# First hand-synchronised five-layer gated graph network: folded gate weights, split-precision matmuls and a pipeline across all five engines

A Trainium2 kernel in raw Bass, reviewed for correctness before it was run.

## The reference

~~~python
import numpy as np
import jax
import jax.numpy as jnp
def _softmax(x, axis=-1):
    return jax.nn.softmax(x, axis=axis)
def _gelu(x):
    return jax.nn.gelu(x, approximate=True)
def _silu(x):
    return jax.nn.silu(x)
def _sigmoid(x):
    return jax.nn.sigmoid(x)
def _layernorm(x, axis=-1, eps=1e-05):
    m = jnp.mean(x, axis=axis, keepdims=True)
    v = jnp.var(x, axis=axis, keepdims=True)
    return (x - m) / jnp.sqrt(v + eps)
def _scatter_add(tgt, idx, src, axis=0):
    return tgt.at[idx].add(src)
def _segment_sum(src, seg, n):
    return jax.ops.segment_sum(src, seg, n)
kernel_name = 'mk_adj_preln_d1_adj_r2_c4dc38'
def setup_inputs(seed: int=0):
    np.random.seed(seed)
    _w = jnp.asarray
    def _rec_inputs():
        import jax
        import jax.numpy as jnp
        _gk = jax.random.key(seed)
        x = 7.22e-05 + 1 * jax.random.normal(jax.random.fold_in(_gk, 1), (64, 128, 128), jnp.float32)
        _w = (1.0 + jnp.arange(128, dtype=jnp.float32)) ** (-0.5)
        _w = _w / _w.mean()
        _pij = jnp.clip(0.0625 * _w[:, None] * _w[None, :], 0.0, 1.0)
        _a = jax.random.uniform(jax.random.fold_in(_gk, 2), (64, 128, 128)) < _pij
        _af = _a.astype(jnp.float32)
        adj = _af
        _nm = jnp.ones((64, 128), dtype=bool)
        nodemask = jnp.where(_nm, 1.0, 0.0).astype(jnp.float32)
        return (x, adj, nodemask)
    x, adj, nodemask = _rec_inputs()
    def _L0_gnn_setup():
        import jax, jax.numpy as jnp
        import numpy as np
        B, N, D, C, L = (64, 256, 128, 128, 5)
        EDGE_P = 0.02
        def _gru_cell(m, h, w_ih, w_hh, b_ih, b_hh):
            gi = m @ w_ih.T + b_ih
            gh = h @ w_hh.T + b_hh
            i_r, i_z, i_n = jnp.split(gi, 3, axis=-1)
            h_r, h_z, h_n = jnp.split(gh, 3, axis=-1)
            r = jax.nn.sigmoid(i_r + h_r)
            z = jax.nn.sigmoid(i_z + h_z)
            n = jnp.tanh(i_n + r * h_n)
            return (1.0 - z) * n + z * h
        key = jax.random.key(seed)
        ks = jax.random.split(key, 8)
        x = jax.random.normal(ks[0], (B, N, D), dtype=jnp.float32)
        adj = (jax.random.uniform(ks[1], (B, N, N)) < EDGE_P).astype(jnp.float32)
        mask = jnp.ones((B, N), dtype=jnp.float32)
        s = 1.0 / np.sqrt(C).astype(np.float32)
        weight = jax.random.uniform(ks[2], (L, C, C), minval=-s, maxval=s, dtype=jnp.float32)
        w_ih = jax.random.uniform(ks[3], (3 * C, C), minval=-s, maxval=s, dtype=jnp.float32)
        w_hh = jax.random.uniform(ks[4], (3 * C, C), minval=-s, maxval=s, dtype=jnp.float32)
        b_ih = jax.random.uniform(ks[5], (3 * C,), minval=-s, maxval=s, dtype=jnp.float32)
        b_hh = jax.random.uniform(ks[6], (3 * C,), minval=-s, maxval=s, dtype=jnp.float32)
        return dict(x=x, adj=adj, mask=mask, weight=weight, w_ih=w_ih, w_hh=w_hh, b_ih=b_ih, b_hh=b_hh)
    _L0_gnn_all = _L0_gnn_setup()
    _L0_gnn_in = {k: v for k, v in _L0_gnn_all.items() if k in ('weight', 'w_ih', 'w_hh', 'b_ih', 'b_hh')}
    del _L0_gnn_all
    return {'x': x, 'adj': adj, 'nodemask': nodemask, 'L0_gnn_weight': _L0_gnn_in['weight'], 'L0_gnn_w_ih': _L0_gnn_in['w_ih'], 'L0_gnn_w_hh': _L0_gnn_in['w_hh'], 'L0_gnn_b_ih': _L0_gnn_in['b_ih'], 'L0_gnn_b_hh': _L0_gnn_in['b_hh']}
def reference(x, adj, nodemask, L0_gnn_weight, L0_gnn_w_ih, L0_gnn_w_hh, L0_gnn_b_ih, L0_gnn_b_hh):
    import jax
    import jax.numpy as jnp
    def _L0_gnn_ref(x, adj, mask, weight, w_ih, w_hh, b_ih, b_hh):
        import jax, jax.numpy as jnp
        import numpy as np
        B, N, D, C, L = (64, 256, 128, 128, 5)
        EDGE_P = 0.02
        def _gru_cell(m, h, w_ih, w_hh, b_ih, b_hh):
            gi = m @ w_ih.T + b_ih
            gh = h @ w_hh.T + b_hh
            i_r, i_z, i_n = jnp.split(gi, 3, axis=-1)
            h_r, h_z, h_n = jnp.split(gh, 3, axis=-1)
            r = jax.nn.sigmoid(i_r + h_r)
            z = jax.nn.sigmoid(i_z + h_z)
            n = jnp.tanh(i_n + r * h_n)
            return (1.0 - z) * n + z * h
        A = (adj != 0).astype(x.dtype)
        h = x
        for l in range(weight.shape[0]):
            m = jnp.einsum('bnd,de->bne', h, weight[l])
            agg = jnp.einsum('bij,bid->bjd', A, m)
            h = _gru_cell(agg, h, w_ih, w_hh, b_ih, b_hh)
        return h * mask[..., None]
    h = jnp.maximum(_layernorm(x, axis=-1), 0.0)
    x = x + _L0_gnn_ref(h, adj, nodemask, L0_gnn_weight, L0_gnn_w_ih, L0_gnn_w_hh, L0_gnn_b_ih, L0_gnn_b_hh)
    return x
_drawn_inputs = setup_inputs
def setup_inputs(seed=0):
    import zlib
    import numpy as np
    out = dict(_drawn_inputs(seed))
    spreads = {}
    factors = {}
    for name, (base, spread) in spreads.items():
        noise = np.random.default_rng([zlib.crc32(name.encode()), seed]).standard_normal(out[name].shape)
        drawn = base * np.exp(spread * noise) if base else spread * noise
        out[name] = jnp.asarray(drawn.astype(out[name].dtype))
    for name, factor in factors.items():
        out[name] = (out[name] * factor).astype(out[name].dtype)
    return out
~~~

## The kernel

A first version; none has passed the check yet.

The kernel computes x plus five GRU message-passing layers over relu(layernorm(x)) for 64 graphs, four graphs to a tile and four tiles in flight. Each layer's message weight is folded into the input gates once at the start, so a layer needs only the adjacency product and the gate products. The large matmuls take their operands as high and low parts, in float32r or fp16, to keep near-fp32 accuracy. All five engines run a software pipeline ordered by explicit semaphores, and the prologue interleaves the weight fold with the layernorm and transpose of the first four tiles.

~~~python
from contextlib import ExitStack
import concourse.bass as bass
from concourse import mybir
ALU = mybir.AluOpType
ACT = mybir.ActivationFunctionType
F32 = mybir.dt.float32
F32R = mybir.dt.float32r
F16 = mybir.dt.float16
P = 128
TG = 4
TILE = TG * P
SLOTS = 4
GATES = 3
EPS = 1e-05
def gnn_kernel(nc, x, adj, maskT, fold_lhs, w_ihT, w_hhT, bias_ih, bias_hh, ident, out):
    B = x.shape[0]
    L = fold_lhs.shape[1]
    GROUPS = B // (TG * SLOTS)
    UNITS = L * SLOTS
    CG = GATES * P
    x_t = x.rearrange("(t g) n d -> t n g d", g=TG)
    adj_t = adj.rearrange("(t g) i j -> t i g j", g=TG)
    out_t = out.rearrange("(t g) n d -> t n g d", g=TG)
    with ExitStack() as ctx:
        def sb(name, shape, dt=F32):
            return ctx.enter_context(nc.sbuf_tensor(name, shape, dt))
        def bank(name):
            return ctx.enter_context(nc.psum_tensor(name, [P, TILE], F32))
        def sem(name):
            return ctx.enter_context(nc.semaphore(name))
        x_all = sb("x_all", [P, B * P])
        a_all = sb("a_all", [P, B * P], F16)
        adj_in = sb("adj_in", [P, SLOTS * TILE])
        mask_sb = sb("mask_sb", [P, B])
        ident_sb = sb("ident_sb", [P, P])
        fold_in = sb("fold_in", [P, L, P])
        wih_sb = sb("wih_sb", [P, CG])
        whh_sb = sb("whh_sb", [P, CG])
        u_hi = sb("u_hi", [P, CG], F32R)
        u_lo = sb("u_lo", [P, CG], F32R)
        v_all = sb("v_all", [P, L * 2 * CG], F32R)
        v_cur = sb("v_cur", [P, 2 * CG], F32R)
        b_ih = sb("b_ih", [P, GATES])
        b_hh = sb("b_hh", [P, GATES])
        b_sum = sb("b_sum", [P, GATES])
        b_zneg = sb("b_zneg", [P, 1])
        bn = sb("bn", [P, TG, 6])
        mean_var = sb("mean_var", [P, TG, 2])
        var_eps = sb("var_eps", [P, TG])
        neg_half = sb("neg_half", [P, TG])
        rstd = sb("rstd", [P, TG])
        neg_mean_rstd = sb("neg_mean_rstd", [P, TG])
        h0 = sb("h0", [P, SLOTS * TILE])
        h = sb("h", [P, SLOTS, TILE])
        h_hi = sb("h_hi", [P, SLOTS, TILE], F32R)
        h_lo = sb("h_lo", [P, SLOTS, TILE], F32R)
        nat_hi = sb("nat_hi", [P, SLOTS, TILE], F16)
        nat_lo = sb("nat_lo", [P, SLOTS, TILE], F16)
        s_hi = sb("s_hi", [P, 2, TILE], F32R)
        s_lo = sb("s_lo", [P, 2, TILE], F32R)
        r = sb("r", [P, TILE])
        z = sb("z", [P, TILE])
        one_z = sb("one_z", [P, TILE])
        rhn = sb("rhn", [P, TILE])
        n = sb("n", [P, TILE])
        zh = sb("zh", [P, TILE])
        zn = sb("zn", [P, TILE])
        out_sb = sb("out_sb", [P, SLOTS, TILE])
        ps_r, ps_z, ps_hn, ps_in = bank("ps_r"), bank("ps_z"), bank("ps_hn"), bank("ps_in")
        ps_s, ps_t, ps_t0, ps_v = bank("ps_s"), bank("ps_t"), bank("ps_t0"), bank("ps_v")
        x_loaded = [sem(f"x_loaded{s}") for s in range(SLOTS)]
        adj_loaded = [sem(f"adj_loaded{s}") for s in range(SLOTS)]
        stored = [sem(f"stored{s}") for s in range(SLOTS)]
        w_loaded, wih_loaded = sem("w_loaded"), sem("wih_loaded")
        misc_loaded, ident_loaded = sem("misc_loaded"), sem("ident_loaded")
        v_mm, v_hi_done, v_lo_done = sem("v_mm"), sem("v_hi_done"), sem("v_lo_done")
        u_hi_done, u_lo_done = sem("u_hi_done"), sem("u_lo_done")
        bias_done, vcur_done = sem("bias_done"), sem("vcur_done")
        bn_done, aggr_done, rstd_done = sem("bn_done"), sem("aggr_done"), sem("rstd_done")
        var_done, half_set = sem("var_done"), sem("half_set")
        nmr_done, h0_done, a_done = sem("nmr_done"), sem("h0_done"), sem("a_done")
        r_mm, z_mm, in_mm = sem("r_mm"), sem("z_mm"), sem("in_mm")
        s_mm, t_mm, t0_mm = sem("s_mm"), sem("t_mm"), sem("t0_mm")
        h_hi_done, h_lo_done = sem("h_hi_done"), sem("h_lo_done")
        nat_hi_done, nat_lo_done = sem("nat_hi_done"), sem("nat_lo_done")
        s_hi_done, s_lo_done = sem("s_hi_done"), sem("s_lo_done")
        r_done, z_done, one_z_done, n_done = sem("r_done"), sem("z_done"), sem("one_z_done"), sem("n_done")
        rhn_done, npre_done, h_done = sem("rhn_done"), sem("npre_done"), sem("h_done")
        zh_done, zn_done, out_done = sem("zh_done"), sem("zn_done"), sem("out_done")
        def gate(w, k, base=0):
            return w[:, base + k * P:base + (k + 1) * P]
        def graph(tile_ap, q):
            return tile_ap[:, q * P:(q + 1) * P]
        def schedule(eng, first, layer_body, last_body, end):
            first()
            with eng.Fori(0, GROUPS - 1) as g:
                with eng.Fori(0, L - 1) as l:
                    layer_body(g, l, True)
                last_body(g)
            with eng.Fori(0, L - 1) as l:
                layer_body(GROUPS - 1, l, False)
            end(GROUPS - 1)
        block = ctx.enter_context(nc.Block())
        @block.sync
        def _(sp):
            def load_x(t, s):
                sp.dma_start(x_all[:, bass.ds(t * TILE, TILE)].rearrange("p (g d) -> p g d", g=TG),
                             x_t[bass.ds(t, 1)].rearrange("t n g d -> n (t g) d")).then_inc(x_loaded[s], 16)
            def load_adj(t, s):
                sp.dma_start(adj_in[:, s * TILE:(s + 1) * TILE].rearrange("p (g d) -> p g d", g=TG),
                             adj_t[bass.ds(t, 1)].rearrange("t n g d -> n (t g) d")).then_inc(adj_loaded[s], 16)
            load_x(0, 0)
            load_adj(0, 0)
            for s in range(1, SLOTS):
                load_x(s, s)
                load_adj(s, s)
            for s in range(SLOTS):
                sp.wait_ge(a_done, s + 1)
                sp.wait_ge(x_loaded[s], 16)
                load_x(SLOTS + s, s)
                load_adj(SLOTS + s, s)
            def store(g):
                for s in range(SLOTS):
                    sp.wait_ge(out_done, g * SLOTS + s + 1)
                    sp.dma_start(out_t[bass.ds(g * SLOTS + s, 1)].rearrange("t n g d -> n (t g) d"),
                                 out_sb[:, s].rearrange("p (g d) -> p g d", g=TG)).then_inc(stored[s], 16)
            with sp.Fori(0, GROUPS - 2) as g:
                for s in range(SLOTS):
                    sp.wait_ge(a_done, g * SLOTS + (SLOTS + s + 1))
                    sp.wait_ge(x_loaded[s], g * 16 + 32)
                    load_x(g * SLOTS + (2 * SLOTS + s), s)
                    load_adj(g * SLOTS + (2 * SLOTS + s), s)
                store(g)
            for g in range(GROUPS - 2, GROUPS):
                store(g)
            for s in range(SLOTS):
                sp.wait_ge(stored[s], 16 * GROUPS)
        @block.tensor
        def _(pe):
            def transpose(dst, src):
                for q in range(TG):
                    last = nc.tensor.transpose(graph(dst, q), graph(src, q), ident_sb[:])
                return last
            def three(ps, w_hi, w_lo, m_hi, m_lo, start, stop):
                nc.tensor.matmul(ps[:], w_hi, m_hi, start=start, stop=False)
                nc.tensor.matmul(ps[:], w_hi, m_lo, start=False, stop=False)
                return nc.tensor.matmul(ps[:], w_lo, m_hi, start=False, stop=stop)
            def h_products(K, s):
                pe.wait_ge(h_lo_done, K + 1)
                for k, (ps, last) in enumerate(((ps_r, False), (ps_z, False), (ps_hn, True))):
                    three(ps, gate(u_hi, k), gate(u_lo, k), h_hi[:, s], h_lo[:, s], True, last)
            def banks_free(K):
                pe.wait_ge(one_z_done, K)
                pe.wait_ge(rhn_done, K)
            def s_products(K, s):
                pe.wait_ge(s_lo_done, K + 1)
                par = s % 2
                for k, (ps, ready) in enumerate(((ps_r, r_mm), (ps_z, z_mm), (ps_in, in_mm))):
                    three(ps, gate(v_cur, k), gate(v_cur, k, CG), s_hi[:, par], s_lo[:, par],
                          k == 2, True).then_inc(ready, 1)
            def aggregate(K, tile, s):
                pe.wait_ge(nat_lo_done, K + 1)
                for q in range(TG):
                    a_q = a_all[:, bass.ds((tile + s) * TILE + q * P, P)]
                    nc.tensor.matmul(graph(ps_s, q), graph(nat_hi[:, s], q), a_q, start=True, stop=False)
                    last = nc.tensor.matmul(graph(ps_s, q), graph(nat_lo[:, s], q), a_q, start=False, stop=True)
                last.then_inc(s_mm, 1)
            def step(K, j, tile, layer_starts, last_layer, next_unit):
                s = (j + 2) % SLOTS
                banks_free(K)
                h_products(K, s)
                transpose_back(K, j, last_layer)
                if next_unit:
                    pe.wait_ge(s_lo_done, K + 1)
                    aggregate(K + 1, tile, (s + 1) % SLOTS)
                pe.wait_ge(n_done, K)
                if layer_starts is not None:
                    pe.wait_ge(vcur_done, layer_starts)
                s_products(K, s)
            def transpose_back(K, j, last_layer):
                pe.wait_ge(h_done, K - 1)
                pe.wait_ge(nat_lo_done, K + 2)
                transpose(ps_t, h[:, j]).then_inc(t_mm, 1)
                if last_layer is not None:
                    transpose_h0(last_layer, j, K + 2)
            def transpose_h0(group, j, before):
                pe.wait_ge(h0_done, group * SLOTS + j + 1)
                pe.wait_ge(h_lo_done, before)
                transpose(ps_t0, h0[:, j * TILE:(j + 1) * TILE]).then_inc(t0_mm, 1)
            def first():
                pe.wait_ge(wih_loaded, 32)
                for l in range(L):
                    if l >= 2:
                        pe.wait_ge(v_lo_done, l - 1)
                    nc.tensor.matmul((ps_v if l % 2 == 0 else ps_in)[:, 0:CG], fold_in[:, l], wih_sb[:],
                                     start=True, stop=True).then_inc(v_mm, 1)
                pe.wait_ge(ident_loaded, 16)
                for s in range(SLOTS):
                    if s == 0:
                        pe.wait_ge(h0_done, 1)
                        transpose(ps_t0, h0[:, 0:TILE]).then_inc(t0_mm, 1)
                        pe.wait_ge(a_done, 1)
                        aggregate(0, 0, 0)
                    else:
                        transpose_h0(0, s, s)
                pe.wait_ge(u_lo_done, 1)
                pe.wait_ge(v_lo_done, L)
                for K in range(2):
                    if K >= 1:
                        banks_free(K)
                    h_products(K, K)
                    pe.wait_ge(s_lo_done, K + 1)
                    pe.wait_ge(a_done, K + 2)
                    aggregate(K + 1, 0, K + 1)
                    if K == 0:
                        pe.wait_ge(vcur_done, 1)
                    else:
                        pe.wait_ge(n_done, K)
                    s_products(K, K)
            def layer_body(g, l, more):
                K0 = pe.snap(g * UNITS + l * SLOTS + 2)
                tile = pe.snap(g * SLOTS + l * 0)
                pe.wait_ge(a_done, g * SLOTS + SLOTS)
                for j in range(SLOTS):
                    starts = g * L + l + 2 if j == 2 else None
                    step(K0 + j, j, tile, starts, None, True)
            def last_body(g):
                for j in range(SLOTS):
                    K = g * UNITS + (UNITS - SLOTS + 2 + j)
                    if j:
                        pe.wait_ge(a_done, (g + 1) * SLOTS + j)
                    starts = g * L + (L + 1) if j == 2 else None
                    step(K, j, g * SLOTS + (SLOTS if j else 0), starts, g + 1, True)
            def end(g):
                for j in range(SLOTS):
                    K = g * UNITS + UNITS - SLOTS + 2 + j
                    if j < 2:
                        step(K, j, g * SLOTS, None, None, j == 0)
                    else:
                        pe.wait_ge(h_done, K - 1)
                        pe.wait_ge(out_done, g * SLOTS + j)
                        transpose(ps_t, h[:, j]).then_inc(t_mm, 1)
            schedule(pe, first, layer_body, last_body, end)
        @block.scalar
        def _(act):
            def layernorm_apply(count, off, h0_off):
                act.wait_ge(nmr_done, count)
                for q in range(TG):
                    last = nc.scalar.activation(h0[:, bass.ds(h0_off + q * P, P)], x_all[:, bass.ds(off + q * P, P)],
                                                ACT.Relu, bias=neg_mean_rstd[:, q:q + 1], scale=rstd[:, q:q + 1])
                last.then_inc(h0_done, 1)
            def initial_state_high(count, s):
                act.wait_ge(t0_mm, count)
                nc.scalar.copy(h[:, s], ps_t0[:])
                nc.scalar.copy(h_hi[:, s], ps_t0[:]).then_inc(h_hi_done, 1)
                nc.scalar.copy(nat_hi[:, s], h0[:, s * TILE:(s + 1) * TILE]).then_inc(nat_hi_done, 1)
            def s_high(K, par):
                act.wait_ge(s_mm, K + 1)
                nc.scalar.copy(s_hi[:, par], ps_s[:]).then_inc(s_hi_done, 1)
            def gates(K):
                act.wait_ge(r_mm, K + 1)
                nc.scalar.activation(r[:], ps_r[:], ACT.Sigmoid, bias=b_sum[:, 0:1]).then_inc(r_done, 1)
                act.wait_ge(z_mm, K + 1)
            def gate_z(K):
                nc.scalar.activation(z[:], ps_z[:], ACT.Sigmoid, bias=b_sum[:, 1:2]).then_inc(z_done, 1)
            def gate_1z(K):
                nc.scalar.activation(one_z[:], ps_z[:], ACT.Sigmoid, bias=b_zneg[:], scale=-1.0).then_inc(one_z_done, 1)
            def gate_n(K):
                act.wait_ge(npre_done, K + 1)
                nc.scalar.activation(n[:], ps_in[:], ACT.Tanh, bias=b_ih[:, 2:3]).then_inc(n_done, 1)
            def copy_v(K, off):
                act.wait_ge(in_mm, K)
                nc.scalar.copy(v_cur[:], v_all[:, bass.ds(off, 2 * CG)]).then_inc(vcur_done, 1)
            def unit(K, v_off):
                gates(K)
                act.wait_ge(zh_done, K)
                gate_z(K)
                act.wait_ge(zn_done, K)
                gate_1z(K)
                if v_off is not None:
                    copy_v(K + 1, v_off)
                gate_n(K)
            def step(K, j, group, v_off, next_unit, this_unit=True):
                if group is not None:
                    initial_state_high(group * SLOTS + j + 1, j)
                if group is None:
                    act.wait_ge(h_done, K - 1)
                    nc.scalar.copy(h_hi[:, j], h[:, j]).then_inc(h_hi_done, 1)
                    act.wait_ge(t_mm, K - 1)
                    nc.scalar.copy(nat_hi[:, j], ps_t[:]).then_inc(nat_hi_done, 1)
                if next_unit:
                    act.wait_ge(in_mm, K)
                    s_high(K + 1, (j + 3) % 2)
                unit(K, v_off)
            def first():
                act.dma_start(wih_sb[:], w_ihT).then_inc(wih_loaded, 16)
                act.dma_start(fold_in[:], fold_lhs).then_inc(wih_loaded, 16)
                act.dma_start(whh_sb[:], w_hhT).then_inc(w_loaded, 16)
                act.wait_ge(v_mm, 1)
                for l in range(L):
                    act.wait_ge(v_mm, l + 1)
                    nc.scalar.copy(v_all[:, 2 * CG * l:2 * CG * l + CG],
                                   (ps_v if l % 2 == 0 else ps_in)[:, 0:CG]).then_inc(v_hi_done, 1)
                    if l == 0:
                        act.wait_ge(w_loaded, 16)
                        nc.scalar.copy(u_hi[:], whh_sb[:]).then_inc(u_hi_done, 1)
                    if l < SLOTS:
                        layernorm_apply(l + 1, l * TILE, l * TILE)
                        initial_state_high(l + 1, l)
                    if l == 0:
                        s_high(0, 0)
                act.wait_ge(v_lo_done, 1)
                nc.scalar.copy(v_cur[:], v_all[:, 0:2 * CG]).then_inc(vcur_done, 1)
                act.wait_ge(bias_done, 1)
                for K in range(2):
                    s_high(K + 1, (K + 1) % 2)
                    gates(K)
                    if K:
                        act.wait_ge(zh_done, K)
                    gate_z(K)
                    if K:
                        act.wait_ge(zn_done, K)
                    gate_1z(K)
                    gate_n(K)
            def layer_body(g, l, more):
                K0 = act.snap(g * UNITS + l * SLOTS + 2)
                for j in range(SLOTS):
                    step(K0 + j, j, None, (l + 1) * (2 * CG) if j == 1 else None, True)
                    if more and j == 3:
                        layernorm_apply(g * SLOTS + l + (SLOTS + 1), (g * SLOTS + l) * TILE + SLOTS * TILE, l * TILE)
            def last_body(g):
                for j in range(SLOTS):
                    step(g * UNITS + (UNITS - SLOTS + 2 + j), j, g + 1, 0 if j == 1 else None, True)
            def end(g):
                for j in range(2):
                    K = g * UNITS + UNITS - SLOTS + 2 + j
                    if j == 0:
                        act.wait_ge(in_mm, K)
                        s_high(K + 1, (j + 3) % 2)
                    unit(K, None)
            schedule(act, first, layer_body, last_body, end)
        @block.vector
        def _(dve):
            def bn_stats(loaded, off, s_sem):
                dve.wait_ge(s_sem, loaded)
                for q in range(TG):
                    last = nc.vector.bn_stats(bn[:, q], x_all[:, bass.ds(off + q * P, P)])
                last.then_inc(bn_done, 1)
            def bn_aggr(count):
                dve.wait_ge(bn_done, count)
                for q in range(TG):
                    last = nc.vector.bn_aggr(mean_var[:, q], bn[:, q])
                last.then_inc(aggr_done, 1)
            def negative_mean_rstd(count):
                dve.wait_ge(rstd_done, count)
                nc.vector.scalar_tensor_tensor(out=neg_mean_rstd[:], in0=mean_var[:, :, 0], scalar=-1.0, in1=rstd[:],
                                               op0=ALU.mult, op1=ALU.mult).then_inc(nmr_done, 1)
            def adjacency(loaded, off, in_off, s_sem):
                dve.wait_ge(s_sem, loaded)
                nc.vector.tensor_scalar(a_all[:, bass.ds(off, TILE)], adj_in[:, bass.ds(in_off, TILE)], 0.0, None,
                                        ALU.not_equal).then_inc(a_done, 1)
            def low(dst, whole, high, done):
                nc.vector.tensor_tensor(dst, whole, high, ALU.subtract).then_inc(done, 1)
            def initial_state_low(count, s):
                dve.wait_ge(h_hi_done, count)
                low(h_lo[:, s], ps_t0[:], h_hi[:, s], h_lo_done)
                dve.wait_ge(nat_hi_done, count)
                low(nat_lo[:, s], h0[:, s * TILE:(s + 1) * TILE], nat_hi[:, s], nat_lo_done)
            def s_low(K, par):
                dve.wait_ge(s_hi_done, K + 1)
                low(s_lo[:, par], ps_s[:], s_hi[:, par], s_lo_done)
            def new_state(K, s):
                dve.wait_ge(zn_done, K + 1)
                nc.vector.tensor_tensor(h[:, s], zn[:], zh[:], ALU.add).then_inc(h_done, 1)
            def n_input(K):
                dve.wait_ge(r_done, K + 1)
                nc.vector.scalar_tensor_tensor(out=rhn[:], in0=ps_hn[:], scalar=b_hh[:, 2:3], in1=r[:],
                                               op0=ALU.add, op1=ALU.mult).then_inc(rhn_done, 1)
                dve.wait_ge(in_mm, K + 1)
                dve.wait_ge(rhn_done, K + 1)
                nc.vector.tensor_tensor(ps_in[:], ps_in[:], rhn[:], ALU.add).then_inc(npre_done, 1)
            def final(tile, g, j, count):
                dve.wait_ge(t_mm, count)
                dve.wait_ge(stored[j], g * 16)
                for q in range(TG):
                    last = nc.vector.scalar_tensor_tensor(
                        out=graph(out_sb[:, j], q), in0=graph(ps_t, q),
                        scalar=mask_sb[:, bass.ds(tile * TG + (j * TG + q), 1)],
                        in1=x_all[:, bass.ds(tile * TILE + (j * TILE + q * P), P)], op0=ALU.mult, op1=ALU.add)
                last.then_inc(out_done, 1)
            def step(K, j, g, last_layer, next_unit):
                if last_layer:
                    dve.wait_ge(h_hi_done, K + 3)
                    low(h_lo[:, j], ps_t0[:], h_hi[:, j], h_lo_done)
                    final(g * SLOTS, g, j, K - 1)
                    dve.wait_ge(nat_hi_done, K + 3)
                    low(nat_lo[:, j], h0[:, j * TILE:(j + 1) * TILE], nat_hi[:, j], nat_lo_done)
                else:
                    dve.wait_ge(h_hi_done, K + 3)
                    low(h_lo[:, j], h[:, j], h_hi[:, j], h_lo_done)
                    dve.wait_ge(nat_hi_done, K + 3)
                    low(nat_lo[:, j], ps_t[:], nat_hi[:, j], nat_lo_done)
                if next_unit:
                    s_low(K + 1, (j + 3) % 2)
                new_state(K - 1, (j + 1) % SLOTS)
                n_input(K)
            def first():
                dve.wait_ge(misc_loaded, 48)
                nc.vector.tensor_tensor(b_sum[:], b_ih[:], b_hh[:], ALU.add).then_inc(bias_done, 1)
                dve.wait_ge(bias_done, 1)
                nc.vector.tensor_scalar(b_zneg[:], b_sum[:, 1:2], -1.0, None, ALU.mult).then_inc(bias_done, 1)
                for l in range(L):
                    v_hi = v_all[:, 2 * CG * l:2 * CG * l + CG]
                    v_lo = v_all[:, 2 * CG * l + CG:2 * CG * (l + 1)]
                    if l < SLOTS:
                        bn_stats(16, l * TILE, x_loaded[l])
                        if l:
                            dve.wait_ge(nmr_done, l)
                        bn_aggr(l + 1)
                    dve.wait_ge(v_hi_done, l + 1)
                    low(v_lo, (ps_v if l % 2 == 0 else ps_in)[:, 0:CG], v_hi, v_lo_done)
                    if l == 0:
                        dve.wait_ge(u_hi_done, 1)
                        low(u_lo[:], whh_sb[:], u_hi[:], u_lo_done)
                    if l < SLOTS:
                        if l:
                            dve.wait_ge(h0_done, l)
                        negative_mean_rstd(l + 1)
                        adjacency(16, l * TILE, l * TILE, adj_loaded[l])
                        initial_state_low(l + 1, l)
                    if l == 0:
                        s_low(0, 0)
                for K in range(2):
                    s_low(K + 1, (K + 1) % 2)
                    if K:
                        new_state(K - 1, K - 1)
                    n_input(K)
            def layer_body(g, l, more):
                K0 = dve.snap(g * UNITS + l * SLOTS + 2)
                ln_tile = g * SLOTS + l + SLOTS
                if more:
                    ln_off = dve.snap(ln_tile * TILE)
                for j in range(SLOTS):
                    step(K0 + j, j, None, False, True)
                    if more and j == 0:
                        for s in range(SLOTS):
                            dve.wait_ge(x_loaded[s], g * 16 + 32)
                        bn_stats(g * 16 + 32, ln_off, x_loaded[0])
                    if more and j == 1:
                        bn_aggr(ln_tile + 1)
                    if more and j == 2:
                        negative_mean_rstd(ln_tile + 1)
                        for s in range(SLOTS):
                            dve.wait_ge(adj_loaded[s], g * 16 + 32)
                        adjacency(g * 16 + 32, ln_off, l * TILE, adj_loaded[0])
            def last_body(g):
                for j in range(SLOTS):
                    step(g * UNITS + (UNITS - SLOTS + 2 + j), j, g, True, True)
            def end(g):
                for j in range(SLOTS):
                    K = g * UNITS + UNITS - SLOTS + 2 + j
                    final(g * SLOTS, g, j, K - 1)
                    if j == 0:
                        s_low(K + 1, (j + 3) % 2)
                    if j < 3:
                        new_state(K - 1, (j + 1) % SLOTS)
                    if j < 2:
                        n_input(K)
            schedule(dve, first, layer_body, last_body, end)
        @block.gpsimd
        def _(pool):
            def inv_std(count):
                pool.wait_ge(aggr_done, count)
                nc.gpsimd.tensor_scalar(var_eps[:], mean_var[:, :, 1], EPS, None, ALU.add).then_inc(var_done, 1)
                pool.wait_ge(var_done, count)
                nc.gpsimd.tensor_tensor(rstd[:], var_eps[:], neg_half[:], ALU.pow).then_inc(rstd_done, 1)
            def unit(K, s, before=True):
                pool.wait_ge(z_done, K + 1)
                if before:
                    pool.wait_ge(h_done, K)
                nc.gpsimd.tensor_tensor(zh[:], z[:], h[:, s], ALU.mult).then_inc(zh_done, 1)
                pool.wait_ge(n_done, K + 1)
                nc.gpsimd.tensor_tensor(zn[:], one_z[:], n[:], ALU.mult).then_inc(zn_done, 1)
            def first():
                pool.dma_start(b_ih[:], bias_ih).then_inc(misc_loaded, 16)
                pool.dma_start(b_hh[:], bias_hh).then_inc(misc_loaded, 16)
                pool.dma_start(ident_sb[:], ident).then_inc(ident_loaded, 16)
                pool.dma_start(mask_sb[:], maskT).then_inc(misc_loaded, 16)
                nc.gpsimd.memset(neg_half[:], -0.5).then_inc(half_set, 1)
                pool.wait_ge(half_set, 1)
                for s in range(SLOTS):
                    if s:
                        pool.wait_ge(h0_done, s)
                    inv_std(s + 1)
                for K in range(2):
                    unit(K, K, K > 0)
            def layer_body(g, l, more):
                K0 = pool.snap(g * UNITS + l * SLOTS + 2)
                for j in range(SLOTS):
                    if more and j == 2:
                        inv_std(g * SLOTS + l + (SLOTS + 1))
                    unit(K0 + j, (j + 2) % SLOTS)
            def last_body(g):
                for j in range(SLOTS):
                    unit(g * UNITS + (UNITS - SLOTS + 2 + j), (j + 2) % SLOTS)
            def end(g):
                for j in range(2):
                    unit(g * UNITS + UNITS - SLOTS + 2 + j, (j + 2) % SLOTS)
            schedule(pool, first, layer_body, last_body, end)
def kernel(x, adj, nodemask, L0_gnn_weight, L0_gnn_w_ih, L0_gnn_w_hh, L0_gnn_b_ih, L0_gnn_b_hh):
    import numpy as np
    import concourse.bacc as bacc
    from concourse.bass_utils import run_bass_kernel_spmd
    nc = bacc.Bacc("TRN2", target_bir_lowering=False, num_devices=1)
    laid_out = {
        "x": np.asarray(x),
        "adj": np.asarray(adj),
        "maskT": np.asarray(nodemask).T,
        "fold_lhs": np.asarray(L0_gnn_weight).transpose(2, 0, 1),
        "w_ihT": np.asarray(L0_gnn_w_ih).T,
        "w_hhT": np.asarray(L0_gnn_w_hh).T,
        "bias_ih": np.asarray(L0_gnn_b_ih).reshape(GATES, P).T,
        "bias_hh": np.asarray(L0_gnn_b_hh).reshape(GATES, P).T,
        "ident": np.eye(P, dtype=np.float32),
    }
    arrays, args = {}, []
    for name, a in laid_out.items():
        a = np.ascontiguousarray(a)
        arrays[f"in_{name}"] = a
        args.append(nc.dram_tensor(f"in_{name}", a.shape, mybir.dt.from_np(a.dtype), kind="ExternalInput").ap())
    out = nc.dram_tensor("out_0", np.asarray(x).shape, F32, kind="ExternalOutput").ap()
    gnn_kernel(nc, *args, out)
    r = run_bass_kernel_spmd(nc, [arrays], core_ids=[0])
    return r.results[0]["out_0"]
~~~

## The check

The check is the build for the chip, then a run in the instruction-level simulator with its race detector on. The run must end, and the outputs must be finite and agree with the reference within bounds. The ways it can end:

A. it passes
B. a data race: two accesses to the same memory (SBUF, PSUM or DRAM) that nothing orders, a PSUM bank conflict among them
C. a semaphore race: a wait that different increments can meet, or an increment or clear that is not ordered with a wait and can change what the wait sees
D. deadlock or hang: instructions wait on each other for ever, whether the build finds the cycle, the simulator stops, or the run times out
E. NaN or inf turns up in an output or on the way
F. wrong values: finite, but they differ from the reference by more than the check allows
G. a read of memory that was never written or still holds another tile's data, or an access out of bounds
H. the build refuses the kernel: no space, an operand or instruction that the hardware rules do not allow, or a check of the builder such as low-precision accumulation
I. the chip stops the program with an error

## The review, before the run

**Space and shapes.** SBUF use is roughly 150 KiB per partition, and the eight PSUM tensors are one 2 KiB bank each. `fold_lhs` as [e, l, d] against `w_ihT` gives W·w_ihᵀ, which is the right fold. `nat` against `a_q` gives (Aᵀh)ᵀ, which is the right layout.

**DMA counts.** Each slot has its own `x_loaded`, `adj_loaded` and `stored`. A new load waits for the previous count (`sp.wait_ge(x_loaded[s], 16)`, then `g * 16 + 32`). `wih_loaded` at 32 and `misc_loaded` at 48 each need every DMA that increments them. These are safe.

**Bias.** ACT waits for `bias_done` at 1 only, but `b_zneg` belongs to the second increment. The earlier `act.wait_ge(v_lo_done, 1)` covers it, because that DVE instruction follows `b_zneg` in DVE order. This is safe if completion on one engine is in order, which the bn loops also assume.

**Steady-state banks.**
- `ps_r` and `ps_z` are released by `one_z_done`, and `ps_hn` by `rhn_done`.
- `ps_in` is released by `n_done`, and `ps_s` by `s_lo_done`.
- `ps_t` is released by `nat_lo_done`, with `h_done` ordering its source.
- `ps_t0` is read by ACT first, and by DVE only after `h_hi_done`.

**`v_cur`.** It is rewritten after `in_mm` reaches K+1, and PE waits for `vcur_done` at `g * L + l + 2`. The counts match over all groups.

**Accumulation.** Each group opens with `start=True` in its own bank. The four column groups of `ps_s` run one after another, so no open group loses its bits.

**Prologue: the place that deserves the least trust.** Three engines interleave the fold with the first state in different orders.

PE issues all five fold matmuls before any transpose. They share two banks, `ps_v` and `ps_in`, under `if l >= 2: pe.wait_ge(v_lo_done, l - 1)`. So l=2 needs `v_lo_done` at 1, l=3 needs 2 and l=4 needs 3. Only after this loop comes `transpose(ps_t0, h0[:, 0:TILE]).then_inc(t0_mm, 1)`.

DVE, trip l=0:
- It runs `bn_stats`, `bn_aggr` and v_lo(0), which brings `v_lo_done` to 1.
- It then runs u_lo, `negative_mean_rstd(1)` and `adjacency`.
- It then enters `initial_state_low(1, 0)`, which begins with `dve.wait_ge(h_hi_done, 1)`. v_lo(1) is in trip l=1, behind that wait.

ACT, trip l=0:
- It runs v_hi(0), u_hi and `layernorm_apply(1, ...)`.
- It then enters `initial_state_high(1, 0)`, which begins with `act.wait_ge(t0_mm, 1)`. `h_hi_done` is first incremented after that wait. v_hi(1) is also behind it.

With numbers: PE issues l=0 and l=1, passes l=2 once `v_lo_done` is 1, and stops at l=3 waiting for 2. DVE cannot reach v_lo(1) until `h_hi_done` is 1. ACT cannot raise `h_hi_done` until `t0_mm` is 1. PE cannot raise `t0_mm` until it leaves the fold loop. The cycle is PE → DVE → ACT → PE.

No other instruction increments `v_lo_done`, `h_hi_done` or `t0_mm` early enough to break it. Pool cannot help: it finishes `inv_std(1)`, passes `h0_done` at 1, and then waits for `aggr_done` at 2, which is DVE's trip l=1. SP waits for `a_done` at 2. All five engines stop, whatever the timing.

**Before that point.** The executed prefix looks ordered. `ps_v` is rewritten at l=2 only after v_lo(0), which itself followed v_hi(0). `whh_sb` reaches DVE through `u_hi_done`. `x_all` reaches ACT through `nmr_done`. A race report ahead of the stall is unlikely. A build refusal is the main alternative, since float32r operands, Pool `pow` and register offsets are all used.

**Numerics.** Three-term float32r products and fp16 hi/lo states should be close to fp32, but the run does not get that far.

Chances: A 2%, B 3%, C 1%, D 87%, E 0.5%, F 1%, G 1%, H 4%, I 0.5%.

Forecast: D

## The result

The version deadlocked.

~~~text
DeadlockException: Deadlock detected!
simulate(): machine quiescent with 34 timeline(s) still parked — deadlock:
  core 0 I-1229: parked on SemWait { wait: SyncWait { sync_type: semaphore, id: 136, ant_name: Some("t0_mm"), wait_mode: sem_ge_imm, wait_value: Some(1), wait_reg: None }, receive_overhead_ns: 8 }
  core 0 I-1230: parked on DeviceAcquire { device: Engine { engine: Activation, component: WAIT_STAGE }, role: OTHER, parts: DeviceParts { mask: 65535, mode: 0 } }
  core 0 I-1231: parked on DeviceAcquire { device: Engine { engine: Activation, component: WAIT_STAGE }, role: OTHER, parts: DeviceParts { mask: 65535, mode: 0 } }
  core 0 I-1233: parked on DeviceAcquire { device: Engine { engine: Activation, component: WAIT_STAGE }, role: OTHER, parts: DeviceParts { mask: 65535, mode: 0 } }
  core 0 I-1235: parked on DeviceAcquire { device: Engine { engine: Activation, component: WAIT_STAGE }, role: OTHER, parts: DeviceParts { mask: 65535, mode: 0 } }
  core 0 I-1237: parked on DeviceAcquire { device: Engine { engine: Activation, component: WAIT_STAGE }, role: OTHER, parts: DeviceParts { mask: 65535, mode: 0 } }
  core 0 I-1238: parked on DeviceAcquire { device: Engine { engine: Activation, component: WAIT_STAGE }, role: OTHER, parts: DeviceParts { mask: 65535, mode: 0 } }
  core 0 I-1239: parked on DeviceAcquire { device: Engine { engine: Activation, component: WAIT_STAGE }, role: OTHER, parts: DeviceParts { mask: 65535, mode: 0 } }
  core 0 I-1240: parked on DeviceAcquire { device: Engine { engine: Activation, component: WAIT_STAGE }, role: OTHER, parts: DeviceParts { mask: 65535, mode: 0 } }
  core 0 I-1246: parked on DeviceAcquire { device: Engine { engine: Activation, component: ISSUE_QUEUE }, role: OTHER, parts: DeviceParts { mask: 65535, mode: 0 } }
  core 0 I-1696: parked on SemWait { wait: SyncWait { sync_type: semaphore, id: 137, ant_name: Some("h_hi_done"), wait_mode: sem_ge_imm, wait_value: Some(1), wait_reg: None }, receive_overhead_ns: 7 }
  core 0 I-1698: parked on DeviceAcquire { device: Engine { engine: DVE, component: WAIT_STAGE }, role: OTHER, parts: DeviceParts { mask: 65535, mode: 0 } }
  core 0 I-1700: parked on DeviceAcquire { device: Engine { engine: DVE, component: WAIT_STAGE }, role: OTHER, parts: DeviceParts { mask: 65535, mode: 0 } }
  core 0 I-1702: parked on DeviceAcquire { device: Engine { engine: DVE, component: WAIT_STAGE }, role: OTHER, parts: DeviceParts { mask: 65535, mode: 0 } }
  core 0 I-1703: parked on DeviceAcquire { device
~~~

## The repair

A later version passed the same check. Against the failing version:

~~~diff
--- before.py
+++ after.py
@@ -47,6 +47,7 @@
         bn = sb("bn", [P, TG, 6])
         mean_var = sb("mean_var", [P, TG, 2])
         var_eps = sb("var_eps", [P, TG])
+        eps = sb("eps", [P, TG])
         neg_half = sb("neg_half", [P, TG])
         rstd = sb("rstd", [P, TG])
         neg_mean_rstd = sb("neg_mean_rstd", [P, TG])
@@ -77,7 +78,7 @@
         u_hi_done, u_lo_done = sem("u_hi_done"), sem("u_lo_done")
         bias_done, vcur_done = sem("bias_done"), sem("vcur_done")
         bn_done, aggr_done, rstd_done = sem("bn_done"), sem("aggr_done"), sem("rstd_done")
-        var_done, half_set = sem("var_done"), sem("half_set")
+        var_done, consts_set = sem("var_done"), sem("consts_set")
         nmr_done, h0_done, a_done = sem("nmr_done"), sem("h0_done"), sem("a_done")
         r_mm, z_mm, in_mm = sem("r_mm"), sem("z_mm"), sem("in_mm")
         s_mm, t_mm, t0_mm = sem("s_mm"), sem("t_mm"), sem("t0_mm")
@@ -165,11 +166,12 @@
                     nc.tensor.matmul(graph(ps_s, q), graph(nat_hi[:, s], q), a_q, start=True, stop=False)
                     last = nc.tensor.matmul(graph(ps_s, q), graph(nat_lo[:, s], q), a_q, start=False, stop=True)
                 last.then_inc(s_mm, 1)
-            def step(K, j, tile, layer_starts, last_layer, next_unit):
+            def step(K, j, tile, layer_starts, next_group, next_unit):
                 s = (j + 2) % SLOTS
                 banks_free(K)
                 h_products(K, s)
-                transpose_back(K, j, last_layer)
+                pe.wait_ge(nat_lo_done, K + 2)
+                transpose_back(K, j, next_group)
                 if next_unit:
                     pe.wait_ge(s_lo_done, K + 1)
                     aggregate(K + 1, tile, (s + 1) % SLOTS)
@@ -177,32 +179,33 @@
                 if layer_starts is not None:
                     pe.wait_ge(vcur_done, layer_starts)
                 s_products(K, s)
-            def transpose_back(K, j, last_layer):
+            def transpose_back(K, j, next_group):
                 pe.wait_ge(h_done, K - 1)
-                pe.wait_ge(nat_lo_done, K + 2)
                 transpose(ps_t, h[:, j]).then_inc(t_mm, 1)
-                if last_layer is not None:
-                    transpose_h0(last_layer, j, K + 2)
+                if next_group is not None:
+                    transpose_h0(next_group, j, K + 2)
             def transpose_h0(group, j, before):
                 pe.wait_ge(h0_done, group * SLOTS + j + 1)
-                pe.wait_ge(h_lo_done, before)
+                if before is not None:
+                    pe.wait_ge(h_lo_done, before)
                 transpose(ps_t0, h0[:, j * TILE:(j + 1) * TILE]).then_inc(t0_mm, 1)
             def first():
-                pe.wait_ge(wih_loaded, 32)
-                for l in range(L):
+                def fold(l):
                     if l >= 2:
                         pe.wait_ge(v_lo_done, l - 1)
                     nc.tensor.matmul((ps_v if l % 2 == 0 else ps_in)[:, 0:CG], fold_in[:, l], wih_sb[:],
                                      start=True, stop=True).then_inc(v_mm, 1)
+                pe.wait_ge(wih_loaded, 32)
+                fold(0)
+                fold(1)
                 pe.wait_ge(ident_loaded, 16)
                 for s in range(SLOTS):
+                    transpose_h0(0, s, s if s else None)
                     if s == 0:
-                        pe.wait_ge(h0_done, 1)
-                        transpose(ps_t0, h0[:, 0:TILE]).then_inc(t0_mm, 1)
                         pe.wait_ge(a_done, 1)
                         aggregate(0, 0, 0)
-                    else:
-                        transpose_h0(0, s, s)
+                    if s + 2 < L:
+                        fold(s + 2)
                 pe.wait_ge(u_lo_done, 1)
                 pe.wait_ge(v_lo_done, L)
                 for K in range(2):
@@ -235,11 +238,19 @@
                 for j in range(SLOTS):
                     K = g * UNITS + UNITS - SLOTS + 2 + j
                     if j < 2:
-                        step(K, j, g * SLOTS, None, None, j == 0)
+                        banks_free(K)
+                        h_products(K, j + 2)
+                    if j == 0:
+                        pe.wait_ge(nat_lo_done, K + 2)
                     else:
-                        pe.wait_ge(h_done, K - 1)
                         pe.wait_ge(out_done, g * SLOTS + j)
-                        transpose(ps_t, h[:, j]).then_inc(t_mm, 1)
+                    transpose_back(K, j, None)
+                    if j == 0:
+                        pe.wait_ge(s_lo_done, K + 1)
+                        aggregate(K + 1, g * SLOTS, SLOTS - 1)
+                    if j < 2:
+                        pe.wait_ge(n_done, K)
+                        s_products(K, j + 2)
             schedule(pe, first, layer_body, last_body, end)
         @block.scalar
         def _(act):
@@ -346,8 +357,7 @@
                 for q in range(TG):
                     last = nc.vector.bn_stats(bn[:, q], x_all[:, bass.ds(off + q * P, P)])
                 last.then_inc(bn_done, 1)
-            def bn_aggr(count):
-                dve.wait_ge(bn_done, count)
+            def bn_aggr():
                 for q in range(TG):
                     last = nc.vector.bn_aggr(mean_var[:, q], bn[:, q])
                 last.then_inc(aggr_done, 1)
@@ -416,7 +426,8 @@
                         bn_stats(16, l * TILE, x_loaded[l])
                         if l:
                             dve.wait_ge(nmr_done, l)
-                        bn_aggr(l + 1)
+                        dve.wait_ge(bn_done, l + 1)
+                        bn_aggr()
                     dve.wait_ge(v_hi_done, l + 1)
                     low(v_lo, (ps_v if l % 2 == 0 else ps_in)[:, 0:CG], v_hi, v_lo_done)
                     if l == 0:
@@ -443,16 +454,17 @@
                 for j in range(SLOTS):
                     step(K0 + j, j, None, False, True)
                     if more and j == 0:
-                        for s in range(SLOTS):
+                        for s in range(1, SLOTS):
                             dve.wait_ge(x_loaded[s], g * 16 + 32)
                         bn_stats(g * 16 + 32, ln_off, x_loaded[0])
                     if more and j == 1:
-                        bn_aggr(ln_tile + 1)
+                        for s in range(1, SLOTS):
+                            dve.wait_ge(adj_loaded[s], g * 16 + 32)
+                        dve.wait_ge(bn_done, ln_tile + 1)
+                        adjacency(g * 16 + 32, ln_off, l * TILE, adj_loaded[0])
+                        bn_aggr()
                     if more and j == 2:
                         negative_mean_rstd(ln_tile + 1)
-                        for s in range(SLOTS):
-                            dve.wait_ge(adj_loaded[s], g * 16 + 32)
-                        adjacency(g * 16 + 32, ln_off, l * TILE, adj_loaded[0])
             def last_body(g):
                 for j in range(SLOTS):
                     step(g * UNITS + (UNITS - SLOTS + 2 + j), j, g, True, True)
@@ -471,7 +483,7 @@
         def _(pool):
             def inv_std(count):
                 pool.wait_ge(aggr_done, count)
-                nc.gpsimd.tensor_scalar(var_eps[:], mean_var[:, :, 1], EPS, None, ALU.add).then_inc(var_done, 1)
+                nc.gpsimd.tensor_tensor(var_eps[:], mean_var[:, :, 1], eps[:], ALU.add).then_inc(var_done, 1)
                 pool.wait_ge(var_done, count)
                 nc.gpsimd.tensor_tensor(rstd[:], var_eps[:], neg_half[:], ALU.pow).then_inc(rstd_done, 1)
             def unit(K, s, before=True):
@@ -486,8 +498,9 @@
                 pool.dma_start(b_hh[:], bias_hh).then_inc(misc_loaded, 16)
                 pool.dma_start(ident_sb[:], ident).then_inc(ident_loaded, 16)
                 pool.dma_start(mask_sb[:], maskT).then_inc(misc_loaded, 16)
-                nc.gpsimd.memset(neg_half[:], -0.5).then_inc(half_set, 1)
-                pool.wait_ge(half_set, 1)
+                nc.gpsimd.memset(eps[:], EPS).then_inc(consts_set, 1)
+                nc.gpsimd.memset(neg_half[:], -0.5).then_inc(consts_set, 1)
+                pool.wait_ge(consts_set, 2)
                 for s in range(SLOTS):
                     if s:
                         pool.wait_ge(h0_done, s)
~~~

## Which parts matter

Each of these was run through the same check:

- only the part of the repair at lines 168 to 172 (from `def step(K, j, tile, layer_starts, last_layer, next_unit):`) of the failing version: deadlocked, as before
- only the part of the repair at lines 180 to 205 (from `def transpose_back(K, j, last_layer):`) of the failing version: passed the check

## Why

The fault is the order of work in PE's `first()`. Three engines run the prologue in different orders, and the orders form a cycle of semaphore waits.

**Code order on each engine.**
- **PE** runs the whole fold loop first, under `if l >= 2: pe.wait_ge(v_lo_done, l - 1)`. The transpose of tile 0, the first increment of `t0_mm`, comes after that loop.
- **ACT**, trip l=0: v_hi(0), u_hi, `layernorm_apply(1, ...)`, then `initial_state_high(1, 0)`. That call waits for `t0_mm` at 1 before its copies, and one of those copies makes the first increment of `h_hi_done`. v_hi(1) comes in trip l=1.
- **DVE**, trip l=0: v_lo(0), which makes `v_lo_done` 1, then u_lo, `negative_mean_rstd`, `adjacency`, then `initial_state_low(1, 0)`. That call starts by waiting for `h_hi_done` at 1. v_lo(1) comes in trip l=1.

**How it stops.** PE issues folds 0 and 1, and fold 2 once `v_lo_done` is 1. Fold 3 needs `v_lo_done` at 2, which is v_lo(1) and stands behind DVE's wait. DVE waits for `h_hi_done`, which stands behind ACT's wait. ACT waits for `t0_mm`, which stands behind PE's fold 3. The simulator's message shows two of the three: I-1229 on `t0_mm` at 1, with Activation instructions queued behind it, and I-1696 on `h_hi_done` at 1. The printed text breaks off before any PE entry, so PE's place comes from the code.

**The repair.** The part at lines 180 to 205 passed alone. It issues `fold(0)` and `fold(1)`, then, for s = 0, 1 and 2, issues `fold(s + 2)` after `transpose_h0(0, s, ...)`. `t0_mm` now rises before fold 2. Fold 3 follows the second transpose, and v_lo(1) no longer depends on anything behind it. This is a cure: each fold that reuses a bank still waits for the `v_lo_done` that frees it.

**A second hang, further on.** The same part also drops `pe.wait_ge(nat_lo_done, K + 2)` from `transpose_back`. There are 4 groups of 20 units. DVE raises `nat_lo_done` 4 times in `first()` and once in each of its 76 steps, and its `end` raises it no more, so it stops at 80. PE's `end` calls `step` at j=1 with K = 3·20 + 20 − 4 + 2 + 1 = 79, which asks for 81. By this count, reordering the folds alone would have moved the hang to the end of the run (not run).

Dropping the wait is safe in the order shown. `pe.wait_ge(h_done, K - 1)` is met by DVE's `new_state(K - 2)`, which DVE issues after the read of `ps_t` that the dropped wait covered. For the `step` at j=1 in PE's `end`, the last earlier read of `ps_t` is DVE's `final` at j=0, which also comes before that `new_state`.

**What is not needed.** Lines 168 to 172 alone deadlocked as before. They put the `nat_lo_done` wait into `step`. Added to the passing part with the old `end`, which calls `step` at j=1, they would bring back the wait for 81 (not run). The rewritten `end`, which waits on `nat_lo_done` only at j=0, goes with them.

The `eps` tile and the Pool add, the moved `bn_aggr` wait, the moved `adjacency` and the shorter `x_loaded` loop have no bearing on this failure: the check passed without them.

The runs do not separate the fold reorder from the dropped wait, since both lie in the passing part. The need for the second rests on the count.

## On a chip

It would hang on a chip as well: the cycle is built from semaphore waits in program order, and no timing breaks it. The Trainium skill's "Debugging Trainium Hangs" names unsatisfiable semaphore waits as a cause of kernel hangs, which end in an execution timeout; no chip run is shown.

## The review in hindsight

The review chose the right letter and the right cycle. The deciding step was listing each engine's first trip in code order and then putting numbers on the fold waits: l=3 needs `v_lo_done` at 2, and v_lo(1) lies behind `h_hi_done`. The two waits it named for ACT and DVE are the ones the tool printed.

It has one real omission. "`ps_t` is released by `nat_lo_done`, with `h_done` ordering its source" is right for the steady state it is listed under, but the review does not follow that wait into the epilogue. In PE's `end`, `step` at j=1 has K=79 and so waits for `nat_lo_done` at 81. DVE's `end` contains no `low(nat_lo...)`, and the total is 80. Comparing the final count with the largest wait would have shown a second hang before any run.

## What to carry to other kernels

When one engine's prologue interleaves two chains of work and another engine finishes one chain before starting the other, write each engine's waits and increments in code order and follow them round until they close or end. A wait that only protects a reused bank can close a cycle when the release it needs sits behind a result the waiting engine has not yet produced. Also compare each semaphore's total with the largest value waited for in the epilogue: a step helper shared with the steady state can ask for an increment that the shortened last trips never make.
